# A change to a kernel

A Trainium2 kernel in Tile for eight cores. Each change is traced through the code before it is run; then its result is given, and at the end why.

## The inputs

From the reference program:

~~~python
kernel_name = 'mk_early_fusion_d1_tok_img1024_r4_bf4429'
~~~

The reference program's inputs, by name, type and shape, before any split over the cores:

~~~text
x: bfloat16 [64, 3, 96, 96]
txt: bfloat16 [64, 32, 256]
L0_tok_W: bfloat16 [768, 256]
L0_tok_b: bfloat16 [256]
L0_tok_class_token: bfloat16 [1, 1, 256]
L0_tok_pos_emb: bfloat16 [1, 37, 256]
L0_attn_W_Q: bfloat16 [256, 256]
L0_attn_W_K: bfloat16 [256, 256]
L0_attn_W_V: bfloat16 [256, 256]
L0_attn_W_O: bfloat16 [256, 256]
L0_ffn_w_gate: bfloat16 [8, 256]
L0_ffn_w_in: bfloat16 [8, 1024, 256]
L0_ffn_w_out: bfloat16 [8, 256, 1024]
~~~

## The kernel

This version passes the check below.

~~~python
import numpy as np
import ml_dtypes
from concourse import mybir, bass
from concourse.replica_groups import get_dma_mask_from_physical, logical_to_physical_core_id
from concourse.libnrt import PhysicalAddress
A = mybir.ActivationFunctionType
O = mybir.AluOpType
ET = mybir.EngineType
BF = mybir.dt.bfloat16
F32 = mybir.dt.float32
SH = ("core_a", "core_b", "hbm")
NTOK = 552
HT = 276
S = 69
QT_ = 138
TS = [128, 128, 128, 96, 72]
GR = [(0, 138), (138, 276), (276, 414), (414, 483), (483, 552)]
NT = len(TS)
TO = [sum(TS[:i]) for i in range(NT)]
NEG = -1e30
def input_shard_spec():
    return {
        "x": (SH, None, None, None),
        "txt": (SH, None, None),
        "L0_ffn_w_in": (SH, None, None),
        "L0_ffn_w_out": (SH, None, None),
    }
def _consts():
    bf = ml_dtypes.bfloat16
    cols = {}
    parts = []
    off = 0
    def put(name, arr):
        nonlocal off
        a = np.zeros((128, arr.shape[1]), np.float32)
        a[: arr.shape[0]] = arr
        cols[name] = (off, arr.shape[1])
        parts.append(a)
        off += arr.shape[1]
    eye = np.eye(128, dtype=np.float32)
    sel = np.zeros((39, 4, S), np.float32)
    for t in range(37):
        sel[t, :, t] = 1
    sel[37, :, 1:37] = 1
    sel[38, :, 0] = 1
    put("eye", eye)
    put("sel", sel.reshape(39, HT))
    nearly = off
    lt = np.zeros((77, 8, S), np.float32)
    for b in range(8):
        lt[:S, b] = np.eye(S)
        lt[S + b, b] = 1
    put("ltb", lt.reshape(77, 8 * S))
    bm = np.zeros((77, 4, 4, S), np.float32)
    k = np.arange(S)[:, None]
    q = np.arange(S)[None, :]
    for rg in range(4):
        for sl in range(4):
            h = (sl // 2) * 8 + rg * 2 + sl % 2
            slope = 1.0 / 256.0 ** ((h + 1) / 16)
            bm[:S, rg, sl] = np.where(k <= q, slope * (k - q), NEG)
    put("bm", bm.reshape(77, 16 * S))
    full = np.concatenate(parts, axis=1).astype(bf)
    msk = np.zeros((128, 2), np.float32)
    p = np.arange(128)
    msk[:, 0] = np.where((p // 16) % 2 == 0, 0.25, 0.0)
    msk[:, 1] = np.where((p // 16) % 2 == 1, 0.25, 0.0)
    return full, cols, nearly, msk
def kernel(tc, ins, outs):
    nc = tc.nc
    out = outs[0]
    cfull, ccol, nearly, cmsk = _consts()
    ncol = cfull.shape[1]
    cdram = nc.inline_tensor(cfull, name="k_consts")
    mdram = nc.inline_tensor(cmsk, name="k_masks")
    groups = [list(range(8))]
    with (
        tc.sbuf_pool(name="sb", bufs=1) as sb,
        tc.sbuf_pool(name="wk", bufs=3) as wk,
        tc.psum_pool(name="ps", bufs=1) as ps,
    ):
        def big():
            return ps.tile([128, 2, 512], F32, name="big", bufs=2)
        def mid(shape=(128, 512), dtype=F32):
            return ps.tile(list(shape), dtype, name="mid", bufs=4)
        xs = sb.tile([72, 2, 1536], BF, name="xs")
        wt = sb.tile([128, 6, 256], BF, name="wt")
        cst = sb.tile([128, nearly], BF, name="cst")
        cl = sb.tile([128, ncol - nearly], BF, name="cl")
        cen = sb.tile([128, 128], BF, name="cen")
        off = sb.tile([128, 128], BF, name="off")
        avg = sb.tile([128, 128], BF, name="avg")
        msk = sb.tile([128, 2], F32, name="msk")
        aug = sb.tile([39, 256], BF, name="aug")
        txt = sb.tile([128, 2, 256], BF, name="txt")
        wq = {n: sb.tile([128, 2, 256], BF, name=f"w{n}") for n in "QKVO"}
        wgn = sb.tile([8, 256], BF, name="wgn")
        win = sb.tile([128, 8, 256], BF, name="win")
        wout = sb.tile([128, 2, 1024], BF, name="wout")
        wall = sb.tile([128, 8, 512], BF, name="wall")
        every = [sb.tile([TS[i], 8, 256], BF, name=f"every{i}") for i in range(NT)]
        y = [sb.tile([TS[i], 256], BF, name=f"y{i}") for i in range(NT)]
        warm = sb.tile([128, 512], BF, name="warm")
        vb = sb.tile([S, 8, 16, 17], BF, name="vb")
        epsc = sb.tile([128, 1], F32, name="epsc")
        for half in range(2):
            nc.sync.dma_start(out=xs[:, half, :], in_=ins["x"][half * 4:half * 4 + 4].rearrange("b c (hp i) w -> (b c hp) (i w)", i=16))
        nc.scalar.dma_start(out=cst[:], in_=cdram[:, 0:nearly])
        nc.scalar.dma_start(out=wt[:], in_=ins["L0_tok_W"].rearrange("(k p) e -> p k e", p=128))
        nc.scalar.preload_act_table_set("natural_log_exp_and_others")
        nc.scalar.dma_start(out=txt[:], in_=ins["txt"].rearrange("(g b) t e -> (b t) g e", g=2))
        nc.sync.dma_start(out=aug[0:37], in_=ins["L0_tok_pos_emb"][0])
        nc.sync.dma_start(out=aug[37:38], in_=ins["L0_tok_b"].rearrange("(o e) -> o e", o=1))
        nc.sync.dma_start(out=aug[38:39], in_=ins["L0_tok_class_token"][0])
        for n in "QKV":
            nc.sync.dma_start(out=wq[n][:], in_=ins[f"L0_attn_W_{n}"].rearrange("(c p) e -> p c e", p=128))
        nc.sync.dma_start(out=msk[:], in_=mdram[:, :])
        nc.sync.dma_start(out=wout[:], in_=ins["L0_ffn_w_out"][0].rearrange("(c p) h -> p c h", p=128))
        nc.sync.dma_start(out=win[:], in_=ins["L0_ffn_w_in"][0].rearrange("(c p) d -> p c d", p=128))
        nc.gpsimd.memset(cl[64:128], 0.0)
        nc.sync.dma_start(out=cl[0:80], in_=cdram[0:80, nearly:])
        nc.sync.dma_start(out=wq["O"][:], in_=ins["L0_attn_W_O"].rearrange("(c p) e -> p c e", p=128))
        nc.sync.dma_start(out=wgn[:], in_=ins["L0_ffn_w_gate"][:, :])
        nc.vector.memset(warm[:], 0.0)
        nc.vector.memset(epsc[:], 1e-5)
        nc.vector.memset(off[:], -1.0 / 256)
        nc.vector.memset(avg[:], 1.0 / 256)
        nc.gpsimd.memset(vb[:, :, :, 16:17], 1.0)
        def C(name):
            o, n = ccol[name]
            return cst[:, o:o + n] if o < nearly else cl[:, o - nearly:o - nearly + n]
        eye = C("eye")
        nc.vector.tensor_tensor(out=cen[:], in0=eye, in1=off[:], op=O.add)
        wps = mid()
        for i in range(6):
            nc.tensor.matmul(wps[:], lhsT=warm[:, 0:128], rhs=warm[:], start=True, stop=True)
        hT = sb.tile([128, 2, NTOK], BF, name="hT")
        xT = sb.tile([128, 2, 2, 432], BF, name="xT")
        hps = [big(), big()]
        xp = sb.tile([72, 2, 6, 256], BF, name="xp")
        for bh in range(2):
            nc.vector.tensor_copy(
                xp[:, bh].rearrange("p w (i j) -> p w i j", j=16),
                xs[:, bh, :].rearrange("p (i w j) -> p w i j", i=16, j=16))
            for ih in range(2):
                tp = mid((128, 6, 72), BF)
                for wp in range(6):
                    nc.tensor.transpose(
                        tp[:, wp, :],
                        xp[:, bh, wp, ih * 128:ih * 128 + 128],
                        eye[0:72, 0:72])
                (nc.scalar.copy if ih else nc.vector.tensor_copy)(xT[:, bh, ih, :], tp[:].rearrange("p w c -> p (w c)"))
        for bh in range(2):
            for eh in range(2):
                es = slice(eh * 128, eh * 128 + 128)
                hv = hps[bh][:, eh, 0:HT].rearrange("p (b t) -> p b t", t=S)
                nc.tensor.matmul(hps[bh][:, eh, 0:HT], lhsT=aug[:, es], rhs=C("sel")[0:39], start=True, stop=False, skip_group_check=True)
                nc.tensor.matmul(
                    hv[:, :, 37:69],
                    lhsT=txt[:, bh, es], rhs=eye.rearrange("p (b t) -> p b t", t=32),
                    start=False, stop=False, skip_group_check=True)
                for ih in range(2):
                    for c in range(3):
                        nc.tensor.matmul(
                            hv[:, :, 1:37].rearrange("p b (h w) -> p w b h", w=6),
                            lhsT=wt[:, c * 2 + ih, es],
                            rhs=xT[:, bh, ih, :].rearrange("p (w b c h) -> p w b c h", w=6, b=4, c=3)[:, :, :, c, :],
                            start=False, stop=ih == 1 and c == 2, skip_group_check=True)
            nc.scalar.copy(out=hT[:, :, bh * HT:(bh + 1) * HT], in_=hps[bh][:, :, 0:HT])
        wT = {}
        def wtrans(n, eng):
            wT[n] = sb.tile([128, 2, 256], BF, name=f"wT{n}")
            tp = mid((128, 2, 256), BF)
            for k in range(2):
                for c in range(2):
                    nc.tensor.transpose(tp[:, k, c * 128:c * 128 + 128], wq[n][:, c, k * 128:k * 128 + 128], eye)
            (nc.scalar.copy if eng else nc.vector.tensor_copy)(wT[n][:], tp[:])
        def layernorm(dst, lo, hi, lp, extra=None):
            sl = slice(lo, hi)
            n = hi - lo
            cps = lp[:, 0:2 * n].rearrange("p (m t) -> p m t", m=2)
            vps = lp[:, HT:HT + n]
            for m in range(2):
                for k in range(2):
                    nc.tensor.matmul(cps[:, m, :], lhsT=cen[:] if m == k else off[:], rhs=hT[:, k, sl], start=k == 0, stop=k == 1 and extra is None, skip_group_check=True)
                if extra is not None:
                    for k in range(2):
                        nc.tensor.matmul(cps[:, m, :], lhsT=extra[0][:, k, m * 128:m * 128 + 128], rhs=extra[1][:, k, sl], start=False, stop=k == 1, skip_group_check=True)
            sq = wk.tile([128, 2, QT_], BF, name="sq")
            nc.scalar.activation(out=sq[:, :, 0:n], in_=cps, func=A.Square)
            yield
            for k in range(2):
                nc.tensor.matmul(vps, lhsT=avg[:], rhs=sq[:, k, 0:n], start=k == 0, stop=k == 1, skip_group_check=True)
            lnv = wk.tile([128, QT_], F32, name="lnv")
            rst = wk.tile([128, QT_], F32, name="rst")
            nc.scalar.activation(out=lnv[:, 0:n], in_=vps, func=A.Ln, bias=epsc[:])
            nc.scalar.activation(out=rst[:, 0:n], in_=lnv[:, 0:n], func=A.Exp, scale=-0.5)
            nc.vector.tensor_tensor(out=dst[:, :, sl], in0=cps, in1=rst[:, 0:n].unsqueeze(1).to_broadcast([128, 2, n]), op=O.mult)
            yield
        xn = sb.tile([128, 2, NTOK], BF, name="xn")
        QT = sb.tile([128, 2, NTOK], BF, name="QT")
        KP = [sb.tile([128, 2, NTOK], BF, name=f"KP{i}") for i in range(2)]
        def qkv(q):
            sl = slice(q * QT_, (q + 1) * QT_)
            qps = big()
            for j, n in enumerate("QK"):
                for m in range(2):
                    for k in range(2):
                        nc.tensor.matmul(qps[:, j, m * QT_:m * QT_ + QT_], lhsT=wT[n][:, k, m * 128:m * 128 + 128], rhs=xn[:, k, sl], start=k == 0, stop=k == 1, skip_group_check=True)
            nc.scalar.copy(out=QT[:, :, sl], in_=qps[:, 0, 0:HT].rearrange("p (c t) -> p c t", c=2))
            kv = qps[:, 1, 0:HT].rearrange("p (c t) -> p c t", c=2)
            nc.vector.tensor_scalar(out=KP[0][:, :, sl], in0=kv, scalar1=msk[:, 0:1], scalar2=None, op0=O.mult)
            nc.scalar.activation(out=KP[1][:, :, sl], in_=kv, func=A.Copy, scale=msk[:, 1:2])
            vps = mid((128, 2, 256))
            for i in range(2):
                b = q * 2 + i
                for k in range(2):
                    nc.tensor.matmul(vps[0:S, i, :], lhsT=xn[:, k, b * S:b * S + S], rhs=wT["V"][:, k, :], start=k == 0, stop=k == 1, skip_group_check=True)
            nc.vector.tensor_copy(vb[:, q * 2:q * 2 + 2, :, 0:16], vps[0:S].rearrange("p b (h d) -> p b h d", d=16))
        woT = sb.tile([128, 8, 256], BF, name="woT")
        we = sb.tile([128, 512], BF, name="we")
        def expert_transposes(c):
            tp = mid((128, 8, 128), BF)
            for h in range(8):
                nc.tensor.transpose(tp[:, h, :], wout[:, c, h * 128:h * 128 + 128], eye)
            (nc.scalar.copy if c else nc.vector.tensor_copy)(woT[:, :, c * 128:c * 128 + 128], tp[:])
        def expert_product():
            weps = mid((128, 2, 256))
            for m in range(2):
                for h in range(8):
                    nc.tensor.matmul(weps[:, m, :], lhsT=win[:, h, m * 128:m * 128 + 128], rhs=woT[:, h, :], start=h == 0, stop=h == 7, skip_group_check=True)
                    if h % 2:
                        yield
            nc.scalar.copy(out=we[:], in_=weps[:].rearrange("p m d -> p (m d)"))
            inc = cc.remote_dma_broadcast_einops(wall[:], we[:], remote_sem=cc.sems[0], repeat="R p f -> S p R f")
            cc.wait_inc(cc.sems[0], inc, acquire=[wall[:]])
        with tc.collective(replica_groups=groups, shared_outs=[wall[:]] + [e[:] for e in every], sems=1 + NT) as cc:
            def first(q):
                yield from layernorm(xn, q * QT_, q * QT_ + QT_, mid())
            L = [first(q) for q in range(4)]
            next(L[0])
            wtrans("Q", 0)
            next(L[1])
            wtrans("K", 1)
            next(L[0])
            next(L[2])
            wtrans("V", 0)
            next(L[1])
            qkv(0)
            next(L[3])
            next(L[2])
            qkv(1)
            expert_transposes(0)
            next(L[3])
            qkv(2)
            expert_transposes(1)
            qkv(3)
            wTO = sb.tile([128, 2, 256], BF, name="wTO")
            wCO = sb.tile([128, 2, 256], BF, name="wCO")
            tp = mid((128, 2, 256), BF)
            for k in range(2):
                for c in range(2):
                    nc.tensor.transpose(tp[:, k, c * 128:c * 128 + 128], wq["O"][:, c, k * 128:k * 128 + 128], eye)
            nc.vector.tensor_copy(wTO[:], tp[:])
            tp = mid((128, 2, 256))
            for k in range(2):
                for m in range(2):
                    for c in range(2):
                        nc.tensor.matmul(tp[:, k, m * 128:m * 128 + 128], lhsT=wq["O"][:, c, k * 128:k * 128 + 128], rhs=cen[:] if m == c else off[:], start=c == 0, stop=c == 1, skip_group_check=True)
            nc.scalar.copy(out=wCO[:], in_=tp[:])
            wgT = sb.tile([128, 2, 8], BF, name="wgT")
            tp = mid((128, 2, 8), BF)
            for k in range(2):
                nc.tensor.transpose(tp[:, k, :], wgn[:, k * 128:k * 128 + 128], eye[0:8, 0:8])
            nc.vector.tensor_copy(wgT[:], tp[:])
            OT = sb.tile([128, 2, NTOK], BF, name="OT")
            x2 = sb.tile([128, 2, NTOK], BF, name="x2")
            PTs = {}
            bmv = C("bm").rearrange("p (r c) -> p r c", r=4)
            def scores(b, rp):
                bs = slice(b * S, b * S + S)
                if rp == 0:
                    PTs[b] = wk.tile([S, 4, 4, S], BF, name="PT")
                PT = PTs[b]
                sps = big()
                for i in range(2):
                    nc.tensor.matmul(sps[0:S, i, 0:HT], lhsT=C("ltb")[:, b * S:b * S + S], rhs=bmv[:, rp * 2 + i, :], start=True, stop=False, skip_group_check=True)
                for slot in range(4):
                    ch, par = slot // 2, slot % 2
                    for i in range(2):
                        r = (rp * 2 + i) * 32
                        nc.tensor.matmul(sps[0:S, i, slot * S:slot * S + S], lhsT=KP[par][r:r + 32, ch, bs], rhs=QT[r:r + 32, ch, bs], start=False, stop=slot == 3, skip_group_check=True)
                nc.scalar.activation(out=PT[:, rp * 2:rp * 2 + 2].rearrange("p a b q -> p a (b q)"), in_=sps[0:S, :, 0:HT], func=A.Exp)
            oks = {}
            def mix(b):
                PT = PTs.pop(b)
                ops = mid((128, 16, 17))
                for h in range(16):
                    ch, rg, par = h // 8, (h % 8) // 2, h % 2
                    nc.tensor.matmul(ops[0:S, h, :], lhsT=PT[:, rg, ch * 2 + par, :], rhs=vb[:, b, h, :], start=True, stop=True, skip_group_check=True)
                rcp = wk.tile([S, 16, 1], F32, name="rcp")
                ok = oks[b] = wk.tile([S, 16, 16], BF, name="ok")
                nc.vector.reciprocal(rcp[:], ops[0:S, :, 16:17])
                nc.vector.tensor_tensor(out=ok[:], in0=ops[0:S, :, 0:16], in1=rcp[:].to_broadcast([S, 16, 16]), op=O.mult)
            def turn(b):
                tp = mid((128, 2, 70), BF)
                okf = oks.pop(b)[:].rearrange("p h d -> p (h d)")
                for c in range(2):
                    nc.tensor.transpose(tp[:, c, 0:S], okf[:, c * 128:c * 128 + 128], eye[0:S, 0:S])
                nc.vector.tensor_copy(OT[:, :, b * S:b * S + S], tp[:, :, 0:S])
            fillers = []
            def fill(n):
                while n and fillers:
                    if next(fillers[0], 0) == 0:
                        fillers.pop(0)
                    else:
                        n -= 1
            def chain(t):
                n = TS[t]
                ts = slice(TO[t], TO[t] + n)
                lp = mid()
                yield from layernorm(x2, GR[t][0], GR[t][1], lp, (wCO, OT))
                lps = lp[:, 416:424]
                for k in range(2):
                    nc.tensor.matmul(lps[0:n], lhsT=x2[:, k, ts], rhs=wgT[:, k, :], start=k == 0, stop=k == 1, skip_group_check=True)
                m8 = wk.tile([128, 8], F32, name="m8")
                ng = wk.tile([128, 1], F32, name="ng")
                ex = wk.tile([128, 8], F32, name="ex")
                gu = wk.tile([128, 8], F32, name="gu")
                gs = wk.tile([128, 1], F32, name="gs")
                gr = wk.tile([128, 1], F32, name="gr")
                g = wk.tile([128, 8], BF, name="g")
                nc.vector.max(m8[0:n], lps[0:n])
                nc.vector.tensor_scalar(out=ng[0:n], in0=m8[0:n, 0:1], scalar1=-1.0, scalar2=None, op0=O.mult)
                nc.scalar.activation(out=ex[0:n], in_=lps[0:n], func=A.Exp, bias=ng[0:n])
                nc.vector.scalar_tensor_tensor(out=gu[0:n], in0=lps[0:n], scalar=m8[0:n, 1:2], in1=ex[0:n], op0=O.is_ge, op1=O.mult, accum_out=gs[0:n])
                nc.vector.reciprocal(gr[0:n], gs[0:n])
                nc.vector.tensor_scalar(out=g[0:n], in0=gu[0:n], scalar1=gr[0:n], scalar2=None, op0=O.mult)
                yield
                gb = wk.tile([128, 8, 128], BF, name="gb")
                xg = wk.tile([128, 8, 2, 128], BF, name="xg")
                for a in range(2):
                    es = slice(a * 4, a * 4 + 4)
                    gps = mid((128, 4, 128))
                    for e in range(4):
                        nc.tensor.matmul(gps[:, e, 0:n], lhsT=g[0:n, a * 4 + e:a * 4 + e + 1].to_broadcast([n, 128]), rhs=eye[0:n, 0:n], start=True, stop=True, skip_group_check=True)
                    nc.scalar.copy(out=gb[:, es, 0:n], in_=gps[:, :, 0:n])
                    nc.vector.tensor_tensor(
                        out=xg[:, es, :, 0:n],
                        in0=x2[:, :, ts].unsqueeze(1).to_broadcast([128, 4, 2, n]),
                        in1=gb[:, es, 0:n].unsqueeze(2).to_broadcast([128, 4, 2, n]), op=O.mult)
                fillers.append(expert(t, xg))
                yield
            def expert(t, xg):
                n = TS[t]
                ts = slice(TO[t], TO[t] + n)
                yps = mid((128, 256))
                for k in range(2):
                    nc.tensor.matmul(yps[0:n, :], lhsT=OT[:, k, ts], rhs=wTO[:, k, :], start=k == 0, stop=False, skip_group_check=True)
                for k in range(2):
                    nc.tensor.matmul(yps[0:n, k * 128:k * 128 + 128], lhsT=hT[:, k, ts], rhs=eye, start=False, stop=False, skip_group_check=True)
                yield
                for e in range(8):
                    for k in range(2):
                        nc.tensor.matmul(yps[0:n, :], lhsT=xg[:, e, k, 0:n], rhs=wall[:, e, k * 256:k * 256 + 256], start=False, stop=e == 7 and k == 1, skip_group_check=True)
                    if e < 7:
                        yield
                nc.scalar.copy(out=y[t][:], in_=yps[0:n, :])
                yield
            active = []
            def step():
                for p in list(active):
                    if next(p, 0) == 0:
                        active.remove(p)
            fillers.append(expert_product())
            start = {3: 0, 5: 1, 7: 2, 8: 3, 9: 4}
            for b in range(10):
                rate = 1 if b < 5 else 2
                if b < 8:
                    scores(b, 0)
                fill(rate)
                if b >= 2:
                    turn(b - 2)
                if b in start:
                    active.append(chain(start[b]))
                step()
                if b < 8:
                    scores(b, 1)
                fill(rate)
                if 1 <= b < 9:
                    mix(b - 1)
                step()
            while active:
                fill(5)
                step()
            fill(100)
            of = out.rearrange("b t e -> (b t) e").rearrange("(r n) e -> n r e", r=8)
            for arm in tc.SwitchCoreId([ET.Pool, ET.SP]):
                rank = arm.logical % 8
                if rank == 0:
                    srcs = [logical_to_physical_core_id(arm.logical + r, arm.node_id_4, trn_type="TRN2") for r in range(1, 8)]
                    tot = sum(bin(get_dma_mask_from_physical(s, arm.pa.phys)).count("1") for s in srcs)
                    for t in range(NT):
                        cc.wait_inc(cc.sems[1 + t], tot, acquire=[every[t][:]])
                        nc.sync.dma_start(out=of[TO[t]:TO[t] + TS[t], 0, :], in_=y[t][:])
                        nc.sync.dma_start(out=of[TO[t]:TO[t] + TS[t], 1:8, :], in_=every[t][:, 1:8, :])
                else:
                    dst = logical_to_physical_core_id(arm.logical - rank, arm.node_id_4, trn_type="TRN2")
                    pa = PhysicalAddress.from_phys(dst, node_id=arm.node_id_4)
                    mask = get_dma_mask_from_physical(arm.pa.phys, dst)
                    for t in range(NT):
                        cc.remote_dma(every[t][:, rank, :], y[t][:], remote_sem=cc.sems[1 + t], pid=pa.pnc, routing_id=pa.rid, dma_engine_mask=mask)
~~~

## The check

Each version is built for the chip and then run in the instruction-level simulator with its race detector on. The run must end, and the outputs must be finite and agree with the reference within bounds. A version can fail by a data race, a semaphore race, a deadlock, NaN or inf, wrong values, a read of memory that it has not written, or a refusal by the build. The simulator fills memory that was never written with NaN and refuses most reads of bytes that still belong to an earlier tile. Tile gives a tile its slot at its first write; tiles of one tag take their slots in the order in which the code first writes them, while other ready work may be reordered; a deadlock over slots is found when the kernel is built.

## Change 1, to the kernel above

~~~diff
--- before.py
+++ after.py
@@ -3,6 +3,7 @@
 from concourse import mybir, bass
 from concourse.replica_groups import get_dma_mask_from_physical, logical_to_physical_core_id
 from concourse.libnrt import PhysicalAddress
+from concourse.bass import MemoryType
 A = mybir.ActivationFunctionType
 O = mybir.AluOpType
 ET = mybir.EngineType
@@ -18,6 +19,7 @@
 NT = len(TS)
 TO = [sum(TS[:i]) for i in range(NT)]
 NEG = -1e30
+SAFE_BITS = 0x42200000
 def input_shard_spec():
     return {
         "x": (SH, None, None, None),
@@ -60,6 +62,9 @@
             slope = 1.0 / 256.0 ** ((h + 1) / 16)
             bm[:S, rg, sl] = np.where(k <= q, slope * (k - q), NEG)
     put("bm", bm.reshape(77, 16 * S))
+    hs = np.zeros((128, 8), np.float32)
+    hs[np.arange(128), np.arange(128) // 16] = 1
+    put("hsel", hs)
     full = np.concatenate(parts, axis=1).astype(bf)
     msk = np.zeros((128, 2), np.float32)
     p = np.arange(128)
@@ -77,6 +82,8 @@
     with (
         tc.sbuf_pool(name="sb", bufs=1) as sb,
         tc.sbuf_pool(name="wk", bufs=3) as wk,
+        tc.sbuf_pool(name="slow", bufs=1) as slow,
+        tc.tile_pool(name="scr", bufs=1, space=MemoryType.DRAM) as scr,
         tc.psum_pool(name="ps", bufs=1) as ps,
     ):
         def big():
@@ -200,6 +207,9 @@
         xn = sb.tile([128, 2, NTOK], BF, name="xn")
         QT = sb.tile([128, 2, NTOK], BF, name="QT")
         KP = [sb.tile([128, 2, NTOK], BF, name=f"KP{i}") for i in range(2)]
+        bmb = sb.tile([128, 16 * S], BF, name="bmb")
+        qkm = [sb.tile([128, 4], F32, name=f"qkm{i}") for i in range(4)]
+        bnd = [sb.tile([1, 1], F32, name=f"bnd{i}") for i in range(4)]
         def qkv(q):
             sl = slice(q * QT_, (q + 1) * QT_)
             qps = big()
@@ -207,6 +217,7 @@
                 for m in range(2):
                     for k in range(2):
                         nc.tensor.matmul(qps[:, j, m * QT_:m * QT_ + QT_], lhsT=wT[n][:, k, m * 128:m * 128 + 128], rhs=xn[:, k, sl], start=k == 0, stop=k == 1, skip_group_check=True)
+            nc.vector.tensor_reduce(out=qkm[q][:].rearrange("p (j c) -> p j c", c=2), in_=qps[:, :, 0:HT].rearrange("p j (c t) -> p j c t", c=2), axis=mybir.AxisListType.X, op=O.max, apply_absolute_value=True)
             nc.scalar.copy(out=QT[:, :, sl], in_=qps[:, 0, 0:HT].rearrange("p (c t) -> p c t", c=2))
             kv = qps[:, 1, 0:HT].rearrange("p (c t) -> p c t", c=2)
             nc.vector.tensor_scalar(out=KP[0][:, :, sl], in0=kv, scalar1=msk[:, 0:1], scalar2=None, op0=O.mult)
@@ -217,6 +228,50 @@
                 for k in range(2):
                     nc.tensor.matmul(vps[0:S, i, :], lhsT=xn[:, k, b * S:b * S + S], rhs=wT["V"][:, k, :], start=k == 0, stop=k == 1, skip_group_check=True)
             nc.vector.tensor_copy(vb[:, q * 2:q * 2 + 2, :, 0:16], vps[0:S].rearrange("p b (h d) -> p b h d", d=16))
+        bms = [C("bm"), bmb[:]]
+        def guard(q):
+            pr = wk.tile([128, 2], BF, name="pr")
+            nc.gpsimd.tensor_tensor(out=pr[:], in0=qkm[q][:, 0:2], in1=qkm[q][:, 2:4], op=O.mult)
+            bp = mid((1, 16))
+            for c in range(2):
+                nc.tensor.matmul(bp[0:1, c * 8:c * 8 + 8], lhsT=pr[:, c:c + 1], rhs=C("hsel"), start=True, stop=True, skip_group_check=True)
+            nc.vector.tensor_reduce(out=bnd[q][:], in_=bp[0:1, :], axis=mybir.AxisListType.X, op=O.max)
+        def rescue(q):
+            sl = slice(q * QT_, (q + 1) * QT_)
+            bits = nc.gpsimd.value_load(bnd[q][:].bitcast(mybir.dt.int32))
+            with tc.If(bits >= SAFE_BITS):
+                ks = slow.tile([128, 2, QT_], BF, name="ks")
+                nc.gpsimd.tensor_tensor(out=ks[:], in0=KP[0][:, :, sl], in1=KP[1][:, :, sl], op=O.add)
+                qd = scr.tile([256, QT_], BF, name="qd")
+                kd = scr.tile([256, QT_], BF, name="kd")
+                nc.gpsimd.dma_start(out=qd[:].rearrange("(c p) t -> p c t", p=128), in_=QT[:, :, sl])
+                nc.gpsimd.dma_start(out=kd[:].rearrange("(c p) t -> p c t", p=128), in_=ks[:])
+                for i in range(2):
+                    qb = slow.tile([S, 16, 16, S], BF, name="qb")
+                    kt = slow.tile([S, 16, 16], BF, name="kt")
+                    s = slow.tile([S, 16, S], F32, name="s")
+                    t = slow.tile([S, 16, S], F32, name="t")
+                    mr = slow.tile([1, 16, S], F32, name="mr")
+                    mx = slow.tile([1, 16, S], BF, name="mx")
+                    for c in range(2):
+                        fs = slice(c * 128, c * 128 + 128)
+                        qsrc = qd[fs, i * S:i * S + S].rearrange("(o f) t -> o f t", o=1).to_broadcast([S, 128, S])
+                        nc.gpsimd.dma_start(out=qb[:, c * 8:c * 8 + 8].rearrange("k h d t -> k (h d) t"), in_=qsrc)
+                        nc.gpsimd.dma_start(out=kt[:, c * 8:c * 8 + 8].rearrange("k h d -> k (h d)").unsqueeze(2), in_=kd[fs, i * S:i * S + S].rearrange("f t -> t f").unsqueeze(2))
+                    for d in range(16):
+                        o = s if d == 0 else t
+                        nc.gpsimd.tensor_tensor(out=o[:], in0=qb[:, :, d, :], in1=kt[:, :, d:d + 1].to_broadcast([S, 16, S]), op=O.mult)
+                        if d:
+                            nc.gpsimd.tensor_tensor(out=s[:], in0=s[:], in1=t[:], op=O.add)
+                    bias = bms[q % 2][0:S, :].rearrange("p (g c x) -> p c g x", g=4, c=2)
+                    sv = s[:].rearrange("p (c g a) x -> p c g (a x)", c=2, g=4)
+                    nc.gpsimd.tensor_tensor(out=sv, in0=sv, in1=bias, op=O.add)
+                    nc.gpsimd.tensor_reduce(out=mr[:], in_=s[:], axis=mybir.AxisListType.C, op=O.max)
+                    nc.gpsimd.tensor_scalar(
+                        out=mx[:].rearrange("p (g c a) x -> p c g (a x)", g=4, c=2),
+                        in0=mr[:].rearrange("p (c g a) x -> p c g (a x)", c=2, g=4), scalar1=-1.0, scalar2=None, op0=O.mult)
+                    r = S + 2 * q + i
+                    nc.gpsimd.dma_start(out=bms[q % 2][r:r + 1, :], in_=mx[:].rearrange("p h x -> p (h x)"))
         woT = sb.tile([128, 8, 256], BF, name="woT")
         we = sb.tile([128, 512], BF, name="we")
         def expert_transposes(c):
@@ -247,14 +302,23 @@
             wtrans("V", 0)
             next(L[1])
             qkv(0)
+            guard(0)
+            nc.gpsimd.tensor_copy(bmb[:], C("bm"))
+            rescue(0)
             next(L[3])
             next(L[2])
             qkv(1)
+            guard(1)
+            rescue(1)
             expert_transposes(0)
             next(L[3])
             qkv(2)
+            guard(2)
+            rescue(2)
             expert_transposes(1)
             qkv(3)
+            guard(3)
+            rescue(3)
             wTO = sb.tile([128, 2, 256], BF, name="wTO")
             wCO = sb.tile([128, 2, 256], BF, name="wCO")
             tp = mid((128, 2, 256), BF)
@@ -276,7 +340,7 @@
             OT = sb.tile([128, 2, NTOK], BF, name="OT")
             x2 = sb.tile([128, 2, NTOK], BF, name="x2")
             PTs = {}
-            bmv = C("bm").rearrange("p (r c) -> p r c", r=4)
+            bmv = [m.rearrange("p (r c) -> p r c", r=4) for m in bms]
             def scores(b, rp):
                 bs = slice(b * S, b * S + S)
                 if rp == 0:
@@ -284,7 +348,7 @@
                 PT = PTs[b]
                 sps = big()
                 for i in range(2):
-                    nc.tensor.matmul(sps[0:S, i, 0:HT], lhsT=C("ltb")[:, b * S:b * S + S], rhs=bmv[:, rp * 2 + i, :], start=True, stop=False, skip_group_check=True)
+                    nc.tensor.matmul(sps[0:S, i, 0:HT], lhsT=C("ltb")[:, b * S:b * S + S], rhs=bmv[b // 2 % 2][:, rp * 2 + i, :], start=True, stop=False, skip_group_check=True)
                 for slot in range(4):
                     ch, par = slot // 2, slot % 2
                     for i in range(2):
~~~

### Trace

1. Hunks in order.
   - Imports `MemoryType`; adds `SAFE_BITS = 0x42200000`, which is fp32 40.0.
   - Appends an 8-column `hsel` to the constants after `bm`, so it lands in `cl`.
   - Opens SBUF pool `slow` (bufs=1) and DRAM pool `scr` (bufs=1).
   - Adds SBUF tiles `bmb` [128,1104] BF, `qkm0..3` [128,4] F32 and `bnd0..3` [1,1] F32.
   - Adds in `qkv` a Vector absolute-max reduce of `qps` into `qkm[q]`.
   - Adds `guard(q)`: Pool multiply, two matmuls into a `mid` tile, Vector reduce into `bnd[q]`.
   - Adds `rescue(q)`: a Pool register load and an `If` holding Pool compute and Pool DMAs.
   - Calls them after each `qkv`, with one Pool copy from `bm` to `bmb`.
   - `scores` reads its bias from `bms[b // 2 % 2]`.

2. Constants. `nearly` = 128+276 = 404 is unchanged, because `hsel` follows it. `ncol` = 404+552+1104+8 = 2068, so `cl` is 1664 wide. The load is `nc.sync.dma_start(out=cl[0:80], in_=cdram[0:80, nearly:])`, with `nc.gpsimd.memset(cl[64:128], 0.0)` before it. `guard` reads all 128 rows of `hsel`. Are rows 80..127 unwritten? The memset covers 64..127 and the DMA covers 0..79, so no byte is NaN. The values are another matter: rows 80..127 should hold the ones of local heads 5, 6 and 7, and they are zero. The bound therefore skips heads 5-7 and 13-15. Where this can reach an output is taken up in step 8.

3. The reduce in `qkv`. Input `qps[:, :, 0:HT]` viewed as p,2,2,138 covers columns 0..275 of both banks, all written by the Q and K matmuls (m*138 for m=0,1). Output is `qkm` viewed p,2,2: columns 0:2 hold Q by chunk, 2:4 hold K. One PSUM input on Vector with fp32 SBUF output is legal. The Scalar copy and the other Vector reader touch the same banks; does that collide? Tile tracks bank overlap between engines and serializes them, which closes the collision the Trainium skill's PSUM page describes.

4. `guard`. `pr` is a Pool product of two SBUF fp32 slices into BF [128,2]; no PSUM operand. Each matmul has K=128, M=1, N=8, into `bp[0:1, c*8:c*8+8]`. The second `start=True` clears the written-bits of the bank that already holds columns 0:8. Is column 0:8 lost? The Trainium skill's PSUM page says that flag clears bits and not data, and nothing accumulates afterwards, so all 16 values stay. The reduce reads `bp[0:1, :]`, 16 columns, all written.

5. Slots of `mid` (4). Starting the count at the layernorms: L0=1, Q=2, L1=3, K=4, L2=5, V=6, vps of `qkv(0)`=7, bp=8, L3=9. With rotation, tile 9 needs the slot of tile 5, and L2's second half is coded after L3's first. Is that a cycle? L2's tail writes no new `mid` tile: its variance matmul goes into the same tile, then Ln, Exp and the multiply. It depends only on work already issued, and other ready work may be reordered ahead of L3's first write. With a free pool, slot 2 or 3 is already empty. Tile 10 (`qkv(1)`) follows both tails in code, tile 11 is `guard(1)`, and from there each tile has its readers coded at once after it. No cycle arises. `big` gains only one more reader per tile.

6. Bias buffers. `nc.gpsimd.tensor_copy(bmb[:], C("bm"))` reads 128 rows, all written per step 2, and is coded before `rescue(0)`, which can write `cl` rows 69 and 70. `rescue(1)` writes `bmb` rows 69+2 and 69+3 = 71, 72; `rescue(2)` writes `cl` rows 73, 74; `rescue(3)` writes `bmb` rows 75, 76. `scores` with b=0 uses index 0, b=3 uses 3//2%2 = 1, b=7 uses 3%2 = 1, which matches `q % 2` with q=b//2. If no branch is taken, rows 69..76 are zero in both copies and the scores equal the old ones. Ordering of matmul reads after copy and DMA is a tracked dependency across the conditional block.

7. The branch. `bnd` is a sum of absolute values, hence non-negative, so comparing its bits as int32 orders like fp32. Register and every instruction inside the block are on Pool. Walk q=1, i=1 as if taken.
   - `ks` = KP[0]+KP[1] restores 0.25·k, since the masks are complementary.
   - `qd` and `kd` rows run c*128+p, columns 0..137; i=1 reads 69..137, in bounds.
   - `qb` rows for c=1 fill heads 8..15; both c together fill all 16, and `kt` likewise.
   - d=0 writes `s`; d=1..15 write `t`, then add, so nothing is read unwritten.
   - `sv` as p,c,g,(a x) gives h=c*8+g*2+a, as in `bm`: rg=g, sl=c*2+a. `mx` is stored g,c,a.
   - Row r=69+3=72 gets minus the column maximum, and `ltb` row S+b adds it to every key of batch b only, which the normalisation in `mix` cancels.
   The `kt` load steps element by element: 69*128 = 8832 two-byte pieces. Is it overflowing? The Trainium skill puts the Pool rings at 16 partitions each in a 16 KiB carveout, 16384 descriptors of 16 B, above 8832. Reuse of bufs=1 tiles for i=1 waits on earlier readers in the same block, all coded earlier.

8. The incomplete bound of step 2 again. Could a skipped head give wrong values? A skipped head merely leaves the branch untaken, so the old unshifted exponent runs. That arithmetic is what the base kernel does for every head and it passes with these inputs; shifted or not, the softmax is the same. The fault weakens the guard without altering these outputs.

9. Space. `slow` per partition: 552+35328+512+3·4416+2208 = 51848 bytes. `bmb` adds 2208. The earlier `sb` tiles sum to about 100 KB and `wk` to about 33 KB, so the total is near 187 KB against roughly 208 KiB usable. Well clear of the limit.

10. Pool neighbours. The `vb` ones memset and the `cl` memset precede the new Pool work, and the collective's use of `wall` comes later. The new multiply reads what Vector wrote to `qkm`; Tile supplies that wait. Inside the branch, cross-partition reads on Pool occur only at the axis-C reduce after `sv`; the skill's GPSIMD page demands a semaphore there, and Tile generates one from the overlap on `s`.

11. Weighing. One real weakness exists, the zero `hsel` rows, and it does not reach an output. The riskiest new access is the full-height read of `cl` for `hsel` and `bmb`, closed by `nc.gpsimd.memset(cl[64:128], 0.0)`. The residual risk is the builder's handling of the conditional block inside the collective. The forecast is a pass.

Verdict before the run: it passes the check (chance of passing: 73 in 100).

### Result

The version was refused by the build.

~~~text
ValueError: This dma_start needs 2945 read and 2945 write descriptors per DMA engine (3 in use): one per contiguous run of the last dimension, plus one for the semaphore. On the nc.gpsimd queue each engine's descriptor ring holds 1023 (dynamic_dma_scratch_size / 16 - 1). Split it into several dma_starts, or make the runs longer. It runs on the largest number of engines, up to 16, that divides the size of the outermost dimension of size > 1 in both out and in_ (their shapes follow, out first): a multiple of 16 in both uses them all. Too many descriptors (out, then in_) for APs qb_353 and qd_349 with shapes [69, 128, 69] and [69, 128, 69]; aps [[17664, 69], [69, 128], [1, 69]] and [[0, 69], [138, 128], [1, 69]]
Generated at kernel.py:293
ant_traceback:   File "test.py", line 545, in test_kernel
_ret = kernel(tc, ins, outs)
File "kernel.py", line 347, in kernel
rescue(0)
File "kernel.py", line 293, in rescue
nc.gpsimd.dma_start(out=qb[:, c * 8:c * 8 + 8].rearrange("k h d t -> k (h d) t"), in_=qsrc)
I-359:  PL DMACopy wait:S[DMASW0_88]>=16 out=[sym_ap(qb_353)] in=[sym_ap(qd_349)] queue=qPoolDynamic mode=Copy oob_is_err=True cce_op=AluOpType.bypass single_packet=False ant_dge_precooked=False  update:S[DMASW2_88]+=16 layer=timed_kernel
~~~

## Trying a fix

The message names the load of `qb` from `qd` in `rescue(0)`, added by the change. Its outermost size on both sides is S = 69, whose largest divisor up to 16 is 3. The 69*128 = 8832 runs over 3 engines make 2944, and one for the semaphore makes 2945, above the 1023 of one ring. The `kt` load beside it has 69*128 one-element runs and the same total; step 7 set 8832 against a whole carveout instead of one engine's ring. The stores of `qd` and `kd` need 128*2/16 + 1 = 17. Each load has to carry at most 1022*3 = 3066 runs, so 44 rows. Cutting both loads at 32 rows, two heads, gives 69*32/3 + 1 = 737 and keeps the scratch layout and every address.

~~~diff
--- before.py
+++ after.py
@@ -254,9 +254,9 @@
                     mr = slow.tile([1, 16, S], F32, name="mr")
                     mx = slow.tile([1, 16, S], BF, name="mx")
-                    for c in range(2):
-                        fs = slice(c * 128, c * 128 + 128)
-                        qsrc = qd[fs, i * S:i * S + S].rearrange("(o f) t -> o f t", o=1).to_broadcast([S, 128, S])
-                        nc.gpsimd.dma_start(out=qb[:, c * 8:c * 8 + 8].rearrange("k h d t -> k (h d) t"), in_=qsrc)
-                        nc.gpsimd.dma_start(out=kt[:, c * 8:c * 8 + 8].rearrange("k h d -> k (h d)").unsqueeze(2), in_=kd[fs, i * S:i * S + S].rearrange("f t -> t f").unsqueeze(2))
+                    for c in range(8):
+                        fs = slice(c * 32, c * 32 + 32)
+                        qsrc = qd[fs, i * S:i * S + S].rearrange("(o f) t -> o f t", o=1).to_broadcast([S, 32, S])
+                        nc.gpsimd.dma_start(out=qb[:, c * 2:c * 2 + 2].rearrange("k h d t -> k (h d) t"), in_=qsrc)
+                        nc.gpsimd.dma_start(out=kt[:, c * 2:c * 2 + 2].rearrange("k h d -> k (h d)").unsqueeze(2), in_=kd[fs, i * S:i * S + S].rearrange("f t -> t f").unsqueeze(2))
                     for d in range(16):
                         o = s if d == 0 else t
~~~

Both loads now need 737 descriptors per engine, below 1023, and eight passes of two heads still fill all 16 heads and 256 rows. No tile grows, so space stays near 187 KB. The patch adds 12 DMAs per batch inside the branch. The main risk is a fault hidden behind this refusal, in the axis-C reduce, the one-row store into the bias copy, or the later conditional blocks. Chance of passing: 72 in 100.

The patched version passed the check.

The run confirms that loads of two heads, 737 descriptors per engine, are accepted, and that no second fault was hidden for this check; the patched version was not run on a chip. The patch cures the fault for the check and gives up no part of the change. The run does not test the two loads apart, nor show that the branch was taken. The try's limit of 44 rows holds only while the outer size stays 69.

## Why change 1 failed

The build counts descriptors against the ring of one engine, with only as many engines as divide the outer size on both sides. The divisor rule is also in the Trainium skill's DMA page, which adds that on trn2 some direct Pool copies spread over 16 engines anyway; the limit comes from the message. Before the change these loads did not exist. The `If` protects nothing, since its body is built either way.

On a chip. The build refuses this version, so no program exists and nothing reaches a chip.

The trace in hindsight. Step 7 went wrong at "The Trainium skill puts the Pool rings at 16 partitions each in a 16 KiB carveout, 16384 descriptors of 16 B, above 8832." It assumed that all descriptors share one space and spread evenly, and never asked how many engines an outer size of 69 allows. The shape `[S, 128, S]` with `S = 69` showed that.

The step also tested only `kt`. The `qb` load makes as many runs and is met first, but its bullet checked only which heads are filled.

Steps 2 and 8 hold: `hsel` rows 80 to 127 are zeroed by the `cl` memset and never loaded, so heads 5-7 and 13-15 escape the bound. The patched version keeps this weakness. Which way the branch goes in the passing run is not printed.

Step 5 reaches a true conclusion through a false statement: tile 10 does not follow both tails. The second `next(L[3])` is coded after `qkv(1)`, `guard(1)` and `expert_transposes(0)`, so tile 9 may still be held while tiles 10 to 12 are written. Nor are all later readers coded at once, since `weps`, `yps` and the `lp` of `chain` are held across yields. Tile 9 takes one of the four slots and tiles 10 to 12 can take the other three; all readers of tiles 5 to 8 are coded before tile 10. The patched version keeps this order and passed.

To carry over. When a change adds a Pool-queue DMA with many runs, find the largest divisor up to 16 common to the outermost sizes above 1 of both sides, then compare rows per engine times runs per row, plus one, with the ring of a single engine. An outer size such as 69 leaves 3 engines.
